# A change to a kernel

A Trainium2 kernel in raw Bass. Each change is traced through the code before it is run; then its result is given, and at the end why.

## The inputs

From the reference program:

~~~python
kernel_name = 'mk_decoder_preln_d2_seqx_r4_066f32'
~~~

The reference program's inputs, by name, type and shape:

~~~text
x: float32 [2, 512, 256]
ctx_1024: float32 [2, 1024, 256]
mask_Bx1x1xS2_if1: int32 [2, 1, 1, 1024]
L0_attn_norm_w: float32 [256]
L0_attn_r_w1: float32 [32, 256]
L0_attn_r_b1: float32 [32]
L0_attn_r_w2: float32 [3, 32]
L0_attn_r_b2: float32 [3]
L0_attn_in_proj_w: float32 [1160, 256]
L0_attn_conv_w: float32 [640, 4]
L0_attn_conv_b: float32 [640]
L0_attn_dt_bias: float32 [8]
L0_attn_A_log: float32 [8]
L0_attn_D_param: float32 [8]
L0_attn_gnorm_w: float32 [512]
L0_attn_out_proj_w: float32 [256, 512]
L0_xattn_wq: float32 [256, 256]
L0_xattn_bq: float32 [256]
L0_xattn_wk: float32 [256, 256]
L0_xattn_bk: float32 [256]
L0_xattn_wv: float32 [256, 256]
L0_xattn_bv: float32 [256]
L0_xattn_wo: float32 [256, 256]
L0_xattn_bo: float32 [256]
L0_ffn_w_router: float32 [256, 8]
L0_ffn_b_router: float32 [8]
L0_ffn_w1: float32 [8, 256, 512]
L0_ffn_b1: float32 [8, 512]
L0_ffn_w2: float32 [8, 512, 256]
L0_ffn_b2: float32 [8, 256]
L1_attn_proj_q: float32 [8, 256, 128]
L1_attn_proj_k: float32 [256, 128]
L1_attn_proj_v: float32 [256, 128]
L1_attn_proj_o: float32 [8, 256, 128]
L1_xattn_Wq: float32 [256, 256]
L1_xattn_Wkv: float32 [32, 256]
L1_xattn_Wc: float32 [256, 256]
L1_ffn_Wr: float32 [8, 256]
L1_ffn_W1: float32 [8, 256, 1024]
L1_ffn_b1: float32 [8, 1024]
L1_ffn_Wo: float32 [1024, 256]
L1_ffn_bo: float32 [256]
L1_ffn_gamma: float32 [256]
L1_ffn_beta: float32 [256]
~~~

## The kernel

This version passes the check below. Parts that the changes do not touch are left out, as marked.

~~~python
from contextlib import ExitStack
import concourse.bass as bass
from concourse import mybir
ALU = mybir.AluOpType
ACT = mybir.ActivationFunctionType
AX = mybir.AxisListType
F32 = mybir.dt.float32
BF16 = mybir.dt.bfloat16
I32 = mybir.dt.int32
U32 = mybir.dt.uint32
P = 128
B, S, D = 2, 512, 256
T = B * S
# ... lines 14 to 16 left out
KD = D // P
BANK = 512
# ... lines 19 to 40 left out
def inverse_deviations_gpsimd(pool, mhalf, mv, rstd, eps, var_ready, eps_added, rstd_ready):
    for b in range(B):
        tiles = slice(b * TB, (b + 1) * TB)
        pool.wait_ge(var_ready, b + 1)
        pool.tensor_scalar(rstd[:, tiles], mv[:, tiles, 1], eps, None, ALU.add).then_inc(eps_added, 1)
# ... lines 46 to 72 left out
class ExpertWeights:
    EXP = 8
# ... lines 75 to 77 left out
        self.F = 512 if self.first else 1024
# ... lines 79 to 85 left out
    def load_expert(self, eng, e):
        def cut(name):
            return self.A[self.pre + name][bass.ds(e, 1), :, :, :].rearrange("e p k f -> p (e k) f")
        F = self.F
        eng.dma_start(self.W1[:, :, bass.ds(e * F, F)], cut("w1")).then_inc(self.loaded, 16)
# ... lines 91 to 109 left out
def mamba_stage(nc, ctx, sh, A):
    HEADS, HD, DI, DS, TAPS = 8, 64, 512, 64, 4
# ... lines 112 to 115 left out
    PS, X, XN, XT, ident = sh.PS, sh.X, sh.XN, sh.XT, sh.ident
    stage = ExitStack()
    mhalf = sh.mhalf
    def sb(name, shape, dt=F32):
        return stage.enter_context(nc.sbuf_tensor("m_" + name, shape, dt))
    def sem(name):
        return ctx.enter_context(nc.semaphore("m_" + name))
# ... lines 123 to 142 left out
    dtr, ab, sp, dt = (sb(n, [HEADS, T]) for n in ("dtr", "ab", "sp", "dt"))
# ... lines 144 to 148 left out
    XH = area.take([P, MX, T])
    BC = sb("BC", [DS, 2, T])
# ... lines 151 to 154 left out
    E = [sb(f"E{n}", [P, 5 * BANK]) for n in range(2)]
# ... lines 156 to 164 left out
    proj_done, proj_taken = sem("proj_done"), sem("proj_taken")
# ... lines 166 to 187 left out
    with stage, nc.Block() as block:
        @block.sync
        def _(sp_):
            for dst, name in ((nw, "m_nw"), (rw1, "m_rw1"), (rw2, "m_rw2"), (rb1, "m_rb1"),
# ... lines 192 to 195 left out
                sp_.dma_start(dst[tuple(slice(None) for _ in dst.shape)], src).then_inc(small_in, 16)
# ... lines 197 to 200 left out
        def _(pool):
# ... lines 202 to 222 left out
            pool.tensor_tensor(base[:, :, :], base[:, :, :], XN[:, :, :], ALU.add).then_inc(base_ready, 1)
# ... lines 224 to 227 left out
            for n in range(B * MX):
# ... lines 229 to 231 left out
                pool.tensor_tensor(YG[:, m, cols], yt[n % 2], SZ[:, m, cols], ALU.mult).then_inc(yg_ready, 1)
# ... lines 233 to 236 left out
        def _(dve):
            c = Chain(dve, own_v)
            layernorm_vector(dve, c.link, X, XL, st6, mv, rstd, var_ready, rstd_ready, normed)
            for b in range(B):
                tiles = slice(b * TB, (b + 1) * TB)
                dve.wait_ge(squared, (b + 1) * TB)
                dve.tensor_scalar(rr[:, tiles], ms[:, tiles], 1.0 / D, RMS_EPS, ALU.mult, ALU.add).then_inc(ms_ready, 1)
            dve.wait_ge(small_in, 16 * NSMALL)
            for i in range(NT):
                dve.wait_ge(rms_ready, i // TB + 1)
                dve.scalar_tensor_tensor(out=XN[:, i, :], in0=XL[:, i, :], scalar=rms[:, i:i + 1],
                                         in1=nw[:, :], op0=ALU.mult, op1=ALU.mult).then_inc(xn_ready, 1)
# ... lines 249 to 265 left out
            dve.tensor_tensor(lg[:, :, :], lg[:, :, :], mxl[:, :].unsqueeze(2).to_broadcast([P, B, 3]),
                              ALU.subtract).then_inc(lg_ready, 1)
            for n, (what, _, rows, m) in enumerate(convs):
                w = cwbc[:, m, :] if what == "bc" else cwx[:, m, :]
                xc, cv = XC[n % 2], CV[n % 2]
                dve.wait_ge(proj_taken, 2 * (n + 2))
# ... lines 272 to 281 left out
                if n == 1:
# ... lines 283 to 287 left out
                    dve.tensor_scalar(TD[:, 1, :, :], PS[:, 2, NT * HEADS:2 * NT * HEADS].rearrange("p (i h) -> p i h", i=NT),
                                      -1.0, None, ALU.mult).then_inc(td_ready, 1)
# ... lines 290 to 294 left out
            dve.tensor_tensor(pmam[:, :], pr[:, :, 1], pr[:, :, 2], ALU.add).then_inc(pr_ready, 1)
            for n in range(B * TB):
# ... lines 297 to 299 left out
                dve.tensor_tensor(GT[:, b, o:o + P], GT[:, b, o:o + P], tri[:, :], ALU.mult).then_inc(g_ready, 1)
            for i in range(NT):
                dve.wait_ge(xh_mm, i + 1)
                dve.tensor_tensor(XD[:, i, :].rearrange("p (h c) -> p h c", h=HEADS),
                                  PS[:, 6 + i % 2, :].rearrange("p (h c) -> p h c", h=HEADS),
                                  TD[:, 0, i, :].unsqueeze(2).to_broadcast([P, HEADS, HD]),
                                  ALU.mult).then_inc(xd_ready, 1)
# ... lines 307 to 323 left out
            def gate(n):
# ... lines 325 to 330 left out
                dve.scalar_tensor_tensor(out=yt[n // 2 % 2], in0=XH[:, m, cols], scalar=Dv[:, m:m + 1],
                                         in1=PS[:, 2 + (n // 2) % 2, :], op0=ALU.mult, op1=ALU.add).then_inc(yt_ready, 1)
            def mean_squares(b):
                tiles = slice(b * TB, (b + 1) * TB)
                dve.wait_ge(ss_mm, b + 1)
                dve.tensor_scalar(gr[:, tiles], PS[:, 7, tiles], 1.0 / DI, GN_EPS, ALU.mult, ALU.add).then_inc(ms_ready, 1)
            def take_output(b):
# ... lines 338 to 341 left out
                for i in range(b * TB, (b + 1) * TB):
                    dve.wait_ge(out_mm, i + 1)
                    dve.scalar_tensor_tensor(out=X[:, i, :], in0=PS[:, out_bank(i), 0:D], scalar=gr[:, i:i + 1],
                                             in1=base[:, i, :], op0=ALU.mult, op1=ALU.add).then_inc(out_taken, 1)
# ... lines 346 to 358 left out
        def silu_of(act, n):
            if n >= len(convs):
                return
            what, _, rows, m = convs[n]
            bias = cbbc[:, m:m + 1] if what == "bc" else cbx[:, m:m + 1]
            dst = BC if what == "bc" else XH
            act.wait_ge(conv_ready, n + 1)
            act.activation(dst[:, m, :], CV[n % 2][0:rows, :, :], ACT.Silu, bias=bias).then_inc(silu_ready, 1)
        @block.scalar
        def _(act):
# ... lines 369 to 379 left out
            for n, (what, _, rows, m) in enumerate(mtiles):
                for b in range(B):
                    j = 2 * n + b
                    act.wait_ge(proj_done, j + 1)
                    src = PS[0:rows, 4 + j % 4, :]
                    if what == "dt":
                        dst = dtr[:, b * S:(b + 1) * S]
                        act.activation(dst, src, ACT.Identity, bias=hp[:, 0:1]).then_inc(proj_taken, 1)
                    elif what == "z":
                        act.activation(SZ[:, m, b * S:(b + 1) * S], src, ACT.Silu).then_inc(proj_taken, 1)
                    else:
# ... lines 391 to 395 left out
                        act.activation(XC[k % 2][0:rows, b, PAD:PAD + S], src, ACT.Copy).then_inc(proj_taken, 1)
                if what == "dt":
                    act.wait_ge(proj_taken, 2)
# ... lines 399 to 443 left out
        def _(pe):
# ... lines 445 to 447 left out
            for n, (what, col, rows, m) in enumerate(mtiles):
                for b in range(B):
                    j = 2 * n + b
                    pe.wait_ge(xT_ready, KD * B)
                    if j >= 4:
                        pe.wait_ge(proj_taken, j - 3)
# ... lines 454 to 456 left out
                    last.then_inc(proj_done, 1)
# ... lines 458 to 478 left out
            pe.wait_ge(proj_taken, 2 * len(mtiles))
# ... lines 480 to 529 left out
            for n in range(B * HEADS):
                b, h = divmod(n, HEADS)
                half = slice((h % 2) * HD, (h % 2 + 1) * HD)
# ... lines 533 to 557 left out
HEADS, HD = 16, 16
GH = 4
NG = HEADS // GH
UNITS = B * NG
VW = 32
# ... lines 563 to 569 left out
TAIL_ROWS = 3
# ... lines 571 to 573 left out
class Attention:
    LOADS = 7
    def __init__(self, nc, ctx, stage, PS, name, NK, KH, ident, identb):
        def sb(n, shape, dt=F32):
            return stage.enter_context(nc.sbuf_tensor(name + n, shape, dt))
        def sem(n):
            return ctx.enter_context(nc.semaphore(name + n))
        self.PS, self.ident, self.identb = PS, ident, identb
        self.NK, self.KT, self.C, self.KH = NK, NK // P, TB * NK // BANK, KH
# ... lines 583 to 605 left out
    def sync(self, sp, load, between, also=None):
# ... lines 607 to 616 left out
    def tensor(self, pe, between=None, meanwhile=None):
        PS, KT, C = self.PS, self.KT, self.C
        def scores(u, buf, rnd, c, j, first=False):
            qt, half = divmod(c, C // TB)
            if c == 0 and j == 0:
                pe.wait_ge(self.loaded[buf], (rnd + 1) * (16 * self.LOADS))
            if not (first and c == 0 and j < 2):
                pe.wait_ge(self.max_done, u * (GH * C) + (GH * c + j - 1))
            pe.matmul(PS[:, j % 2, :], self.Qs[buf][:, j, qt * P:(qt + 1) * P],
                      self.Ks[buf][:, j % self.KH, half * BANK:(half + 1) * BANK],
                      start=True, stop=True).then_inc(self.s_done, 1)
        def transposed_scores(u, buf, kt, p, first):
            if kt == 0 and p == 0:
                pe.wait_ge(self.q_ready, u * 2 + 2)
            if not (first and kt == 0):
                pe.wait_ge(self.exp_done, u * (2 * KT) + (2 * kt + p - 1))
            for j in (2 * p, 2 * p + 1):
                last = pe.matmul(PS[:, 2 + j, :], self.Ks[buf][:, j % self.KH, kt * P:(kt + 1) * P],
                                 self.Qs[buf][:, j, :], start=True, stop=True)
            last.then_inc(self.st_done, 1)
        def values(u, buf, kt, p, first=False):
            pe.wait_ge(self.exp_done, u * (2 * KT) + (2 * kt + p + 1))
            if kt == 0 and p == 0 and not first:
                pe.wait_ge(self.o_copied, u)
            for j in (2 * p, 2 * p + 1):
                last = pe.matmul(PS[32 * j:32 * j + 32, 6, :], self.Vs[buf][:, kt, j % self.KH, :],
                                 self.E[kt % 2][:, j, :], start=(kt == 0), stop=(kt == KT - 1),
# ... lines 644 to 657 left out
        def step(u, buf, nxt, first=False, last=False):
# ... lines 659 to 665 left out
            for kt in range(KT):
                for p in range(2):
                    if not last and kt > 0:
                        scores(u + 1, (buf + 1) % 3, nxt, kt, 2 * p)
                    transposed_scores(u, buf, kt, p, first)
                    if not last:
                        scores(u + 1, (buf + 1) % 3, nxt, kt, 2 + p if kt == 0 else 2 * p + 1)
                    if kt > 0:
                        values(u, buf, kt - 1, p, first)
                if kt == 1 and not first:
                    output_transposes(u - 1)
                if last:
                    meanwhile(pe, kt, KT)
        for c in range(C):
            for j in range(GH):
# ... lines 681 to 688 left out
    def vector(self, dve, between=None, meanwhile=None):
        PS, C = self.PS, self.C
        def maxima(u, c, heads=range(GH)):
            qt, half = divmod(c, C // TB)
            for j in heads:
                dve.wait_ge(self.s_done, u * (GH * C) + (GH * c + j + 1))
                dve.tensor_reduce(self.mx[:, qt, j, half:half + 1], PS[:, j % 2, :], AX.X,
                                  ALU.max).then_inc(self.max_done, 1)
        def negated(u, first=False):
            dve.wait_ge(self.max_done, (u + 1) * (GH * C))
# ... lines 699 to 706 left out
            dve.tensor_scalar(self.MT[:, :, :, 0], self.m[:, :, :], -1.0, None, ALU.mult).then_inc(self.m_final, 1)
            dve.wait_ge(self.m_final, u * 2 + 2)
            dve.scalar_tensor_tensor(out=self.MT[:, :, :, 1], in0=self.m[:, :, :], scalar=-1.0,
                                     in1=self.MT[:, :, :, 0], op0=ALU.mult,
                                     op1=ALU.subtract).then_inc(self.m_ready, 1)
        def tails(u, buf):
            dve.wait_ge(self.mT_done, u + 1)
            for j in (2, 3):
                last = dve.tensor_copy(self.Qs[buf][TAIL:ROWS, j, :],
                                       PS[32 * j:32 * j + TAIL_ROWS, 7, :].bitcast(BF16)[:, 0:S])
            last.then_inc(self.q_ready, 1)
        def normalise(u):
            src = PS[:, 7, :].rearrange("p (t j c) -> p t j c", t=TB, j=GH)
            dve.wait_ge(self.oT_done, u + 1)
            dve.reciprocal(self.rc[:, :, :], src[:, :, :, HD]).then_inc(self.own, 1)
            dve.wait_ge(self.own, u + 1)
            for qt in range(TB):
                last = dve.tensor_tensor(
                    self.Otok[:, bass.ds(u, 1), qt, :]
                    .rearrange("p u (j c) -> p (u j) c", j=GH),
                    src[:, qt, :, 0:HD], self.rc[:, qt, :].unsqueeze(2).to_broadcast([P, GH, HD]), ALU.mult)
# ... lines 728 to 753 left out
    def scalar(self, act):
        PS, KT = self.PS, self.KT
        def tails(u, buf):
            act.wait_ge(self.mT_done, u + 1)
            for j in (0, 1):
                last = act.activation(self.Qs[buf][TAIL:ROWS, j, :],
                                      PS[32 * j:32 * j + TAIL_ROWS, 7, :].bitcast(BF16)[:, 0:S], ACT.Copy)
            last.then_inc(self.q_ready, 1)
        def copy_output(u, last=False):
# ... lines 763 to 768 left out
        def step(u, buf, nxt, first=False, last=False):
            tails(u, buf)
            for kt in range(KT):
                for p in range(2):
                    act.wait_ge(self.st_done, u * (2 * KT) + (2 * kt + p + 1))
                    if not (first and kt < 2):
                        act.wait_ge(self.av_done, u * (2 * KT) + (2 * kt + p - 3))
                    act.activation(self.E[kt % 2][:, 2 * p:2 * p + 2, :], PS[:, 2 + 2 * p:4 + 2 * p, :],
                                   ACT.Exp, scale=0.25).then_inc(self.exp_done, 1)
                if kt == 0 and not first:
                    copy_output(u - 1)
        self.steps(act, step)
        copy_output(UNITS - 1, last=True)
class Splitter:
    def __init__(self, nc, ctx, space, name, dst, rows, n):
        self.F, self.R = [space[:, i, :] for i in range(2)], [space[:, 2 + i, :] for i in range(2)]
        self.dst, self.rows, self.n = dst, rows, n
        self.f_ready, self.p0_ready, self.r_ready, self.p1_ready, self.p2_ready = (
            ctx.enter_context(nc.semaphore(f"{name}{s}"))
            for s in ("f_ready", "p0_ready", "r_ready", "p1_ready", "p2_ready"))
    def buffer(self, dve, n):
        if n >= 2:
            dve.wait_ge(self.r_ready, n - 1)
        return self.F[n % 2][0:self.rows[n]]
    def scalar(self, act, lo, hi):
        for n in range(lo, hi + 1):
            if n < hi:
                act.wait_ge(self.f_ready, n + 1)
                act.activation(self.dst(n, 0), self.F[n % 2][0:self.rows[n]], ACT.Copy).then_inc(self.p0_ready, 1)
            if n > lo:
# ... lines 799 to 811 stand in the diff
def store_query_tails(sp, q_stack, qtail, done):
    sp.dma_start(q_stack[:, Q_DRAM - TAIL_ROWS:, :, :].rearrange("u r h n -> r u (h n)"),
                 qtail[:, :].unsqueeze(1).to_broadcast([TAIL_ROWS, UNITS, GH * S])).then_inc(done, 16)
def store_parts(sp, stack, order, parts, b, done):
    groups = NG // KD
    for slot, part in enumerate(order):
        for g in range(groups):
            dst = stack[b * NG:(b + 1) * NG, slot * HD:(slot + 1) * HD, :, :]
            dst = dst.rearrange("(m g) d h n -> g (d h) m n", m=KD)[g]
            src = parts(part)[g * GH * HD:(g + 1) * GH * HD, :, :]
            sp.dma_start(dst, src).then_inc(done, 16)
def load_unit(sp, at, q_stack, k_stack, values):
    def load(u, buf):
        for dst, src, runs in ((at.Ks[buf], k_stack, K_RUNS), (at.Qs[buf], q_stack, Q_RUNS)):
            for r, row in enumerate(runs):
                lo, hi = STACK_RUNS[r], STACK_RUNS[r + 1]
                sp.dma_start(dst[lo:hi, :, :], src[bass.ds(u, 1), row:row + hi - lo, :, :]
                             .rearrange("u r h n -> r (u h) n")).then_inc(at.loaded[buf], 16)
        sp.dma_start(at.Vs[buf][:, :, :, :],
                     values[:, bass.ds(u, 1), :, :, :].rearrange("p u t h c -> p (u t) h c")).then_inc(at.loaded[buf], 16)
    return load
class OutputProjection:
    def __init__(self, at, sh, sem, w, w_in, w_loads):
        self.at, self.sh, self.w, self.w_in, self.w_loads = at, sh, w, w_in, w_loads
        self.o_placed, self.oT_done, self.oT_ready, self.out_mm, self.out_taken = (
            sem("po_" + n) for n in ("o_placed", "oT_done", "oT_ready", "out_mm", "out_taken"))
    @staticmethod
    def bank(i):
# ... lines 840 to 849 left out
    def project(self, pe, tiles):
        for i in tiles:
# ... lines 852 to 855 left out
            for k in range(KD):
                last = pe.matmul(self.sh.PS[:, self.bank(i), 0:D], self.sh.XT[:, k, i * P:(i + 1) * P],
                                 self.w[:, k, :], start=(k == 0), stop=(k == KD - 1))
            last.then_inc(self.out_mm, 1)
    def tensor_meanwhile(self, pe, kt, KT):
        if kt == KT // 4:
            self.transposes(pe, 0)
        for n in range(2):
            if kt == KT // 2 + n:
# ... lines 865 to 868 left out
    def vector(self, dve, b):
        sh = self.sh
        dve.wait_ge(self.at.o_normed, (b + 1) * NG)
        dve.tensor_copy(sh.XN[:, b * TB:(b + 1) * TB, :].rearrange("p t (g c) -> p g t c", g=NG),
                        self.at.Otok[:, b * NG:(b + 1) * NG, :, :]).then_inc(self.o_placed, 1)
        for k in range(KD):
            dve.wait_ge(self.oT_done, b * KD + k + 1)
            dve.tensor_copy(sh.XT[:, k, b * S:(b + 1) * S], sh.PS[:, k, :]).then_inc(self.oT_ready, 1)
        for i in range(b * TB, (b + 1) * TB):
            dve.wait_ge(self.out_mm, i + 1)
            dve.tensor_tensor(sh.X[:, i, :], sh.X[:, i, :], sh.PS[:, self.bank(i), 0:D],
                              ALU.add).then_inc(self.out_taken, 1)
class Norm:
    def __init__(self, nc, ctx, stage, sh, name, eps=1e-05):
        def sb(n, shape):
            return stage.enter_context(nc.sbuf_tensor(name + n, shape, F32))
        self.sh, self.eps = sh, eps
        self.st6, self.mv, self.rstd = sb("st6", [P, NT, 6]), sb("mv", [P, NT, 2]), sb("rstd", [P, NT])
        self.own, self.var_ready, self.eps_added, self.rstd_ready, self.xn_ready, self.xT_done, self.xT_ready = (
            ctx.enter_context(nc.semaphore(name + n))
# ... lines 889 to 898 left out
    def scalar(self, act):
        for g in range(KD * B):
            b, k = divmod(g, KD)
            act.wait_ge(self.xT_done, g + 1)
            act.activation(self.sh.XT[:, k, b * S:(b + 1) * S], self.sh.PS[:, g, :], ACT.Copy).then_inc(self.xT_ready, 1)
def cross_stage(nc, ctx, sh, A):
    NK = 1024
    PS, X, XN, XT = sh.PS, sh.X, sh.XN, sh.XT
    stage = ExitStack()
    def sb(name, shape, dt=F32):
        return stage.enter_context(nc.sbuf_tensor("c_" + name, shape, dt))
    def sem(name):
        return ctx.enter_context(nc.semaphore("c_" + name))
# ... lines 912 to 914 left out
    VB = sb("VB", [P, UNITS, NK // P, GH, VW])
    at = Attention(nc, ctx, stage, PS, "c_a", NK, GH, sh.ident, sh.identb)
    ctxT = area.take([P, KD, B * NK])
    wq, wk, wv = (area.take([P, KD, D]) for _ in range(3))
    bq, bk = area.take([P, KD]), area.take([P, KD])
    bv = area.take([P, D])
    maski = at.E[0][:, :, :].rearrange("p j s -> p (j s)").bitcast(I32).rearrange("p (b n) -> p b n", b=B)
    ind = area.take([P, B, NK])
    ktc = area.take([TAIL_ROWS, 2])
    otok = at.Otok[0:TAIL_ROWS, :, :, :].rearrange("r u t c -> r (u t c)").bitcast(BF16)
    ktail = otok[:, 0:B * NK].rearrange("r (b n) -> r b n", b=B)
    KP = [area.take([P, B, KD, NK], BF16) for _ in range(3)]
    QP = [area.take([P, KD, T], BF16) for _ in range(3)]
    q_stack = nc.dram_tensor("c_q_stack", [UNITS, Q_DRAM, GH, S], BF16, kind="Internal").ap()
    k_stack = nc.dram_tensor("c_k_stack", [UNITS, K_DRAM, GH, NK], BF16, kind="Internal").ap()
    small_in, wv_in, wo_in, mask_in = (sem(n) for n in ("small_in", "wv_in", "wo_in", "mask_in"))
    ctx_in = [sem(f"ctx_in{b}") for b in range(B)]
    NSMALL = 6
    proj_done, proj_taken = sem("proj_done"), sem("proj_taken")
    ind_ready, tail_ready, tail_stored = sem("ind_ready"), sem("tail_ready"), sem("tail_stored")
    k_stored = [sem(f"k_stored{b}") for b in range(B)]
    q_stored = [sem(f"q_stored{b}") for b in range(B)]
    v_ones, xb_ready, qtail_set = sem("v_ones"), sem("xb_ready"), sem("qtail_set")
    NKC = B * KD * 2
    NV = B * NK // P
    NQC = B * KD
# ... lines 941 to 946 stand in the diff
            return KP[part][:, b, m, half * BANK:(half + 1) * BANK]
        b, m = divmod(n, KD)
        return QP[part][:, m, b * S:(b + 1) * S]
    sp_l = Splitter(nc, ctx, at.E[1][:, :, :], "c_s", dst, [P] * (NKC + NQC), NKC + NQC)
    projection = OutputProjection(at, sh, sem, wo, wo_in, 2)
    with stage, nc.Block() as block:
        @block.sync
        def _(sp):
            for d, name in ((wq, "c_wq"), (bq, "c_bq"), (wk, "c_wk"), (bk, "c_bk"), (ktc, "c_ktc"), (bv, "c_bv")):
                sp.dma_start(d[tuple(slice(None) for _ in d.shape)], A[name]).then_inc(small_in, 16)
            sp.dma_start(maski, A["mask"].unsqueeze(0).to_broadcast([P, B, NK])).then_inc(mask_in, 16)
            for b in range(B):
                sp.dma_start(ctxT[:, :, b * NK:(b + 1) * NK], A["ctxT"][:, :, b * NK:(b + 1) * NK]).then_inc(ctx_in[b], 16)
            sp.dma_start(wv[:, :, :], A["c_wv"]).then_inc(wv_in, 16)
            sp.dma_start(wo[:, :, :], A["c_wo"]).then_inc(wo_in, 16)
            sp.dma_start(bo[:, :], A["c_bo"]).then_inc(wo_in, 16)
            sp.wait_ge(qtail_set, 2)
            store_query_tails(sp, q_stack, at.qtail, tail_stored)
            sp.wait_ge(tail_ready, B)
            for b in range(B):
                for h in range(GH):
                    sp.dma_start(k_stack[b * NG:(b + 1) * NG, K_DRAM - TAIL_ROWS:, h, :].rearrange("u r n -> r u n"),
                                 ktail[:, b, :].unsqueeze(1).to_broadcast([TAIL_ROWS, NG, NK])).then_inc(tail_stored, 16)
            for b in range(B):
                sp.wait_ge(sp_l.p2_ready, (b + 1) * KD)
                store_parts(sp, q_stack, Q_ROWS, lambda part: QP[part][:, :, b * S:(b + 1) * S], b, q_stored[b])
            def store_k(b):
                sp.wait_ge(sp_l.p2_ready, NQC + (b + 1) * NKC // B)
# ... lines 975 to 987 stand in the diff
                weights.load_expert(sp, e)
        @block.gpsimd
        def _(pool):
            pool.memset(at.qtail[:, :], 0.0).then_inc(qtail_set, 1)
            nm.gpsimd(pool)
            pool.wait_ge(qtail_set, 1)
            pool.tensor_scalar(at.qtail[:, :], at.qtail[:, :], sh.query_tail[:, 0:1], None,
                               ALU.add).then_inc(qtail_set, 1)
            pool.wait_ge(qtail_set, 2)
            for g in range(UNITS):
                last = pool.memset(VB[:, g, :, :, HD:VW], 1.0)
            last.then_inc(v_ones, 1)
            sp_l.gpsimd(pool, 0, NKC + NQC)
            pool.wait_ge(wo_in, 32)
            pool.wait_ge(nm.xn_ready, B)
            for i in range(NT):
                last = pool.tensor_tensor(X[:, i, :], X[:, i, :], bo[:, :], ALU.add)
            last.then_inc(xb_ready, 1)
        @block.vector
# ... lines 1007 to 1039 stand in the diff
        @block.scalar
        def _(act):
            nm.scalar(act)
            sp_l.scalar(act, 0, NQC + NKC)
            act.wait_ge(sp_l.p2_ready, NQC + NKC)
            at.scalar(act)
        @block.tensor
# ... lines 1047 to 1083 stand in the diff
            projection.tensor(pe)
def shared_kv_stage(nc, ctx, sh, A):
    H, DK = 8, 128
    UN = B * H
    G = UN * TB
    LAG = 3
    STEPS = G + 2 * TB + LAG + 1
    def output_part(g):
        v, m = divmod(g - LAG, TB)
        return v - 1, m
    def projection_part(g):
        v, i = divmod(g - LAG - 1, TB)
        return v - 2, i
    PS, X, XN, XT = sh.PS, sh.X, sh.XN, sh.XT
    stage = ExitStack()
    def sb(name, shape, dt=F32):
        return stage.enter_context(nc.sbuf_tensor("s_" + name, shape, dt))
    def sem(name):
        return ctx.enter_context(nc.semaphore("s_" + name))
    nm = Norm(nc, ctx, stage, sh, "s_n")
    wq, wo = sb("wq", [P, H, KD, DK]), sb("wo", [P, H, D])
    wk, wv = sb("wk", [P, KD, DK]), sb("wv", [P, KD, DK])
    KTr, V = sb("KT", [P, T]), sb("V", [P, NT, DK])
    QT = [sb(f"QT{n}", [P, S]) for n in range(2)]
    NPB = LAG + 2
    Pr = [sb(f"Pr{n}", [P, S]) for n in range(NPB)]
# ... lines 1110 to 1119 left out
    with stage, nc.Block() as block:
        @block.sync
        def _(sp):
            sp.dma_start(wk[:, :, :], A["s_wk"]).then_inc(wkv_in, 16)
            sp.dma_start(wv[:, :, :], A["s_wv"]).then_inc(wkv_in, 16)
            sp.dma_start(wq[:, :, :, :], A["s_wq"]).then_inc(wq_in, 16)
# ... lines 1126 to 1129 left out
        def _(pool):
            nm.gpsimd(pool)
            for g in range(G):
# ... lines 1133 to 1135 left out
                pool.tensor_scalar(Pn[g % NPB][:, :], Pr[g % NPB][:, :], rs[:, g % NPB:g % NPB + 1], None,
                                   ALU.mult).then_inc(pn_ready, 1)
        @block.vector
        def _(dve):
# ... lines 1140 to 1146 left out
            def maximum(g):
# ... lines 1148 to 1152 left out
                dve.tensor_scalar(nmx[:, g % NPB:g % NPB + 1], mx[:, g % NPB:g % NPB + 1], -1.0, None,
                                  ALU.mult).then_inc(nmx_ready, 1)
# ... lines 1155 to 1159 left out
            def take_transposes(g):
                n, qt = divmod(g, TB)
# ... lines 1162 to 1166 left out
            def take_output(b):
                for bank in range(2):
                    dve.wait_ge(y_mm, (b + 1) * H)
                    i = b * TB + 2 * bank
                    dve.tensor_tensor(X[:, i:i + 2, :], X[:, i:i + 2, :],
                                      PS[:, 6 + bank, :].rearrange("p (i d) -> p i d", i=2),
                                      ALU.add).then_inc(y_taken, 1)
# ... lines 1174 to 1184 left out
        def _(act):
# ... lines 1186 to 1200 left out
            for g in range(STEPS):
                n, qt = divmod(g, TB)
# ... lines 1203 to 1214 left out
        def _(pe):
# ... lines 1216 to 1218 left out
            for b in range(B):
                for k in range(KD):
                    last = pe.matmul(PS[:, 4 + b, :], wk[:, k, :], XT[:, k, b * S:(b + 1) * S],
                                     start=(k == 0), stop=(k == KD - 1))
                last.then_inc(kv_mm, 1)
            for i in range(0, NT, 2):
# ... lines 1225 to 1227 left out
                for j in range(2):
                    for k in range(KD):
                        last = pe.matmul(PS[:, 4 + n % 4, j * DK:(j + 1) * DK], XT[:, k, (i + j) * P:(i + j + 1) * P],
                                         wv[:, k, :], start=(k == 0), stop=(k == KD - 1))
# ... lines 1232 to 1236 left out
            def query_part(n, k):
                b, h = divmod(n, H)
                if n >= 1 and k == 0:
                    pe.wait_ge(q_ready, n)
                last = pe.matmul(PS[:, 4, :], wq[:, h, k, :], XT[:, k, b * S:(b + 1) * S],
# ... lines 1242 to 1244 left out
            def scores(g):
                n, qt = divmod(g, TB)
# ... lines 1247 to 1269 left out
            def project(n, i):
                b, h = divmod(n, H)
# ... lines 1272 to 1282 left out
            for g in range(STEPS):
                n, qt = divmod(g, TB)
# ... lines 1285 to 1296 left out
class Context:
    def __init__(self, nc, ctx, A):
        def sb(n, shape):
            return ctx.enter_context(nc.sbuf_tensor("ctx_" + n, shape, F32))
        NK = A["h_ctxT"].shape[2]
        self.NKT = NK // P
        self.ctxT = sb("T", [P, KD, NK])
        self.w = sb("w", [P, KD, 2 * HD])
        self.kv = sb("kv", [P, self.NKT, 2 * HD])
        self.rows = nc.dram_tensor("ctx_rows", [NK, 2 * HD], F32, kind="Internal").ap()
        self.loaded, self.mm, self.ready, self.stored = (
            ctx.enter_context(nc.semaphore("ctx_" + n)) for n in ("loaded", "mm", "ready", "stored"))
        self.A = A
    def load(self, sp):
        sp.dma_start(self.w[:, :, :], self.A["h_wkv"]).then_inc(self.loaded, 16)
        sp.dma_start(self.ctxT[:, :, :], self.A["h_ctxT"]).then_inc(self.loaded, 16)
    def tensor(self, pe, bank):
        pe.wait_ge(self.loaded, 32)
        for t in range(self.NKT):
            for k in range(KD):
                last = pe.matmul(bank[:, t * 2 * HD:(t + 1) * 2 * HD], self.ctxT[:, k, t * P:(t + 1) * P],
                                 self.w[:, k, :], start=(k == 0), stop=(k == KD - 1), skip_group_check=True)
        last.then_inc(self.mm, 1)
    def vector(self, dve, bank):
        dve.wait_ge(self.mm, 1)
        dve.tensor_copy(self.kv[:, :, :], bank.rearrange("p (t c) -> p t c", t=self.NKT)).then_inc(self.ready, 1)
    def store(self, sp):
        sp.wait_ge(self.ready, 1)
        sp.dma_start(self.rows.rearrange("(t p) c -> p t c", p=P), self.kv[:, :, :]).then_inc(self.stored, 16)
def hard_cross_stage(nc, ctx, sh, A):
    NK = 1024
    PS, X, XN, XT = sh.PS, sh.X, sh.XN, sh.XT
    stage = ExitStack()
    def sb(name, shape, dt=F32):
        return stage.enter_context(nc.sbuf_tensor("h_" + name, shape, dt))
    def sem(name):
        return ctx.enter_context(nc.semaphore("h_" + name))
    nm = Norm(nc, ctx, stage, sh, "h_n")
    wc = sb("wc", [P, KD, D])
    VB = sb("VB", [P, UNITS, TB, 1, VW])
    at = Attention(nc, ctx, stage, PS, "h_a", S, 1, sh.ident, sh.identb)
    ctxT = sh.context.ctxT
    wq = sb("wq", [P, KD, D])
    QF = sb("QF", [P, KD, T])
    QP = [sb(f"QP{n}", [P, KD, T], BF16) for n in range(3)]
    KP = [sb(f"KP{n}", [HD, B, S], BF16) for n in range(3)]
    ktail = sb("ktail", [TAIL_ROWS, S], BF16)
    ktc = sb("ktc", [TAIL_ROWS, 1])
# ... lines 1345 to 1347 left out
    GM = sb("GM", [P, NT, 2 * HD])
    q_stack = nc.dram_tensor("h_q_stack", [UNITS, Q_DRAM, GH, S], BF16, kind="Internal").ap()
# ... lines 1350 to 1353 left out
    kT_mm, v_ones, v_ready, qtail_set = (sem(n) for n in ("kT_mm", "v_ones", "v_ready", "qtail_set"))
    tail_zero, tail_ready, tail_stored = (sem(n) for n in ("tail_zero", "tail_ready", "tail_stored"))
# ... lines 1356 to 1358 left out
    NQC = B * KD
    def dst(n, part):
        if n < NQC:
            b, m = divmod(n, KD)
            return QP[part][:, m, b * S:(b + 1) * S]
        return KP[part][:, n - NQC, :]
    LATER = 2
    spl = Splitter(nc, ctx, at.E[1][:, :, :], "h_s", dst, [P] * NQC + [HD] * B, NQC + B)
    projection = OutputProjection(at, sh, sem, wc, wc_in, 1)
    with stage, nc.Block() as block:
        @block.sync
        def _(sp):
            sp.dma_start(ktc[:, :], A["h_ktc"]).then_inc(small_in, 16)
            sp.dma_start(wq[:, :, :], A["h_wq"]).then_inc(w_in, 16)
# ... lines 1373 to 1375 left out
            def spread(rows, src):
                return rows[:, :, 0, :].rearrange("u r n -> r u n"), src.unsqueeze(1).to_broadcast([src.shape[0], rows.shape[0], S])
            sp.wait_ge(tail_ready, 1)
            d, src = spread(k_stack[:, K_DRAM - TAIL_ROWS:, :, :], ktail[:, :])
            sp.dma_start(d, src).then_inc(tail_stored, 16)
            for b in range(B):
                sp.wait_ge(spl.p2_ready, (b + 1) * KD)
                store_parts(sp, q_stack, Q_ROWS, lambda part: QP[part][:, :, b * S:(b + 1) * S], b, q_stored[b])
            def store_k(b):
                sp.wait_ge(spl.p2_ready, NQC + b + 1)
                for slot, part in enumerate(K_ROWS):
                    d, src = spread(k_stack[b * NG:(b + 1) * NG, slot * HD:(slot + 1) * HD, :, :], KP[part][:, b, :])
                    sp.dma_start(d, src).then_inc(k_stored[b], 16)
            def rest():
                store_k(1)
                sp.wait_ge(k_stored[1], 16 * len(K_ROWS))
                sp.wait_ge(q_stored[1], 16 * Q_STORES)
                sp.wait_ge(v_ready, B)
# ... lines 1394 to 1398 left out
            at.sync(sp, load_unit(sp, at, q_stack, k_stack, VB), rest)
        @block.gpsimd
        def _(pool):
            nm.gpsimd(pool)
            pool.memset(VB[:, :, :, :, :], 1.0).then_inc(v_ones, 1)
            pool.memset(at.qtail[:, :], 0.0).then_inc(qtail_set, 1)
            pool.wait_ge(qtail_set, 1)
            pool.wait_ge(v_ones, 1)
            pool.tensor_scalar(at.qtail[:, :], at.qtail[:, :], sh.query_tail[:, 0:1], None,
                               ALU.add).then_inc(qtail_set, 1)
            pool.memset(ktail[:, :], 0.0).then_inc(tail_zero, 1)
            pool.wait_ge(small_in, 16)
            pool.wait_ge(tail_zero, 1)
            pool.wait_ge(qtail_set, 2)
            pool.tensor_scalar(ktail[:, :], ktail[:, :], ktc[:, 0:1], None, ALU.add).then_inc(tail_ready, 1)
            pool.wait_ge(tail_ready, 1)
            spl.gpsimd(pool, 0, NQC)
            pool.wait_ge(sh.context.stored, 16)
            def find(b):
                for i in range(b * TB, (b + 1) * TB):
                    pool.wait_ge(row_ready, i + 1)
                    pool.indirect_dma_start(out=GM[:, i, :], out_offset=None, in_=sh.context.rows,
                                            in_offset=bass.IndirectOffsetOnAxis(ap=row[:, i:i + 1], axis=0),
                                            ).then_inc(found[b], 16)
            find(0)
            spl.gpsimd(pool, NQC, NQC + 1)
            find(1)
            spl.gpsimd(pool, NQC + 1, NQC + 2)
        @block.vector
        def _(dve):
            nm.vector(dve)
# ... lines 1430 to 1435 stand in the diff
                dve.wait_ge(sc_mm, i + 1)
                dve.max(top[:, i, :], PS[:, bank:bank + 2, :]).then_inc(top_ready, 1)
                dve.wait_ge(top_ready, i + 1)
                dve.max_index(idx[:, i, :], top[:, i, :],
                              PS[:, bank:bank + 2, :].rearrange("p h n -> p (h n)")).then_inc(idx_ready, 1)
                dve.wait_ge(idx_ready, i + 1)
                dve.tensor_scalar(row[:, i:i + 1], idx[:, i, 0:1], float(b * NK), None, ALU.add).then_inc(row_ready, 1)
            def take_found(b):
                dve.wait_ge(kT_mm, b + 1)
                dve.tensor_copy(spl.buffer(dve, NQC + b), PS[0:HD, 7, :]).then_inc(spl.f_ready, 1)
# ... lines 1446 to 1451 stand in the diff
            take_found(0)
            for i in range(TB + LATER, NT):
                best(i)
            at.vector(dve, between=lambda: take_found(1), meanwhile=lambda: projection.vector(dve, 0))
            projection.vector(dve, 1)
        @block.scalar
        def _(act):
            nm.scalar(act)
            for n in range(NQC):
                b, m = divmod(n, KD)
                act.wait_ge(spl.f_ready, n + 1)
                act.activation(QF[:, m, b * S:(b + 1) * S], spl.F[n % 2], ACT.Copy).then_inc(qf_ready, 1)
                spl.scalar(act, n, n + 1)
            spl.scalar(act, NQC, NQC + 1)
            spl.scalar(act, NQC + 1, NQC + 2)
            act.wait_ge(spl.p2_ready, NQC + B)
            at.scalar(act)
        @block.tensor
        def _(pe):
            nm.tensor(pe)
            pe.wait_ge(w_in, 16)
            pe.wait_ge(nm.xT_ready, KD * B)
            for n in range(NQC):
                b, m = divmod(n, KD)
                for k in range(KD):
                    last = pe.matmul(PS[:, 4 + n, :], wq[:, k, m * P:(m + 1) * P], XT[:, k, b * S:(b + 1) * S],
                                     start=(k == 0), stop=(k == KD - 1))
                last.then_inc(qf_mm, 1)
            def context_scores(i):
# ... lines 1481 to 1484 left out
                for half in range(2):
                    for k in range(KD):
                        c0 = b * NK + half * BANK
                        last = pe.matmul(PS[:, 2 * (i % 2) + half, :], QF[:, k, i * P:(i + 1) * P],
                                         ctxT[:, k, c0:c0 + BANK], start=(k == 0), stop=(k == KD - 1))
                last.then_inc(sc_mm, 1)
            def found_keys(b):
                pe.wait_ge(found[b], 16 * TB)
                pe.wait_ge(spl.f_ready, NQC + b)
                for i in range(TB):
                    last = pe.transpose(PS[0:HD, 7, i * P:(i + 1) * P], GM[:, b * TB + i, 0:HD], sh.ident[:, :])
# ... lines 1496 to 1502 left out
            def between():
                found_keys(1)
                pe.wait_ge(spl.f_ready, NQC + B)
            at.tensor(pe, between=between, meanwhile=projection.tensor_meanwhile)
            projection.tensor(pe)
def experts_stage(nc, ctx, sh, A, layer):
    first = layer == 0
    weights = sh.weights[layer]
    EXP, F, KF, pre = weights.EXP, weights.F, weights.KF, weights.pre
    NB1 = F // BANK
    PS, X, XN, XT = sh.PS, sh.X, sh.XN, sh.XT
    stage = ExitStack()
    def sb(name, shape, dt=F32):
        return stage.enter_context(nc.sbuf_tensor(pre + name, shape, dt))
    def sem(name):
        return ctx.enter_context(nc.semaphore(pre + name))
# ... lines 1519 to 1522 left out
    B1 = sb("B1", [P, EXP * F])
# ... lines 1524 to 1532 left out
    before = sb("before", [P, NT + 1, EXP])
# ... lines 1534 to 1542 left out
    Hs = [sb(f"H{n}", [P, F]) for n in range(2)]
# ... lines 1544 to 1571 left out
    def rows(t):
        return bass.ds(t * P, P)
    with stage, nc.Block() as block:
        @block.sync
        def _(sp):
# ... lines 1577 to 1580 left out
            sp.dma_start(B1[:, :], A[pre + "b1"].to_broadcast([P, EXP * F])).then_inc(b_in, 16)
# ... lines 1582 to 1587 left out
            def load(t, p):
                if not known_below(t, 2):
                    sp.wait_ge(xsT_mm, t - 1)
                sp.dma_start(Xs[p][:, :], xs[rows(t), :]).then_inc(xs_in[p], 16)
            def step(t, p):
# ... lines 1593 to 1595 left out
                sp.dma_start(ys[rows(t), :], Ys[p][:, :]).then_inc(stored[p], 16)
# ... lines 1597 to 1610 left out
        def _(pool):
# ... lines 1612 to 1619 left out
            if not first:
# ... lines 1621 to 1623 left out
                for i in range(NT):
                    last = pool.tensor_tensor(XN[:, i, :], XN[:, i, :], B2[:, :], ALU.add)
# ... lines 1626 to 1640 left out
        def _(dve):
# ... lines 1642 to 1659 left out
            if first:
                dve.tensor_tensor(lg[:, :, :], lg[:, :, :], top[:, :, 0:1].to_broadcast([P, NT, EXP]),
                                  ALU.subtract).then_inc(lg_ready, 1)
# ... lines 1663 to 1694 left out
            def hidden(t, p):
# ... lines 1696 to 1700 left out
                dve.tensor_tensor(Hs[p][:, :], PS[:, b0:b0 + NB1, :].rearrange("p h n -> p (h n)"),
                                  B1[:, bass.ds(e * F, F)], ALU.add).then_inc(h_sum, 1)
# ... lines 1703 to 1719 left out
            if first:
                for i in range(NT):
                    dve.wait_ge(gathered[i // TB], 16 * TB)
                    dve.scalar_tensor_tensor(out=X[:, i, :], in0=YG[:, i, :], scalar=prob[:, i:i + 1],
                                             in1=X[:, i, :], op0=ALU.mult, op1=ALU.add).then_inc(xb_ready, 1)
# ... lines 1725 to 1787 left out
        def _(pe):
# ... lines 1789 to 1825 left out
            def transpose_h(t, p):
# ... lines 1827 to 1832 left out
                for k in range(KF):
                    bank = 5 + p if first else 5 + k // TB
# ... lines 1835 to 1865 left out
def layouts(np, I):
# ... lines 1867 to 1872 left out
    def rows(v):
# ... lines 1874 to 1952 left out
def decoder(nc, A, out, stages=None):
    ctx = ExitStack()
    with ctx:
        sh = Shared()
        sh.PS = ctx.enter_context(nc.psum_tensor("PS", [P, 8, BANK], F32))
        sh.X = ctx.enter_context(nc.sbuf_tensor("X", [P, NT, D], F32))
        sh.XN = ctx.enter_context(nc.sbuf_tensor("XN", [P, NT, D], F32))
        sh.XT = ctx.enter_context(nc.sbuf_tensor("XT", [P, KD, T], F32))
        sh.mhalf = ctx.enter_context(nc.sbuf_tensor("mhalf", [P, NT], F32))
        sh.zero = ctx.enter_context(nc.sbuf_tensor("zero", [P, D], F32))
        sh.ident = ctx.enter_context(nc.sbuf_tensor("ident", [P, P], F32))
        sh.identb = ctx.enter_context(nc.sbuf_tensor("identb", [P, P], BF16))
        sh.query_tail = ctx.enter_context(nc.sbuf_tensor("query_tail", [TAIL_ROWS, 1], F32))
        sh.area = ctx.enter_context(nc.sbuf_tensor("area", [P, AREA], F32))
# ... lines 1967 to 1989 left out
~~~

## The check

Each version is built for the chip and then run in the instruction-level simulator with its race detector on. The run must end, and the outputs must be finite and agree with the reference within bounds. A version can fail by a data race, a semaphore race, a deadlock, NaN or inf, wrong values, a read of memory that it has not written, or a refusal by the build. The simulator fills memory that was never written with NaN and refuses most reads of bytes that still belong to an earlier tile.

## Change 1, to the kernel above

~~~diff
--- before.py
+++ after.py
@@ -799,13 +799,15 @@
                 act.wait_ge(self.r_ready, n)
                 act.activation(self.dst(n - 1, 1), self.R[(n - 1) % 2][0:self.rows[n - 1]],
                                ACT.Copy).then_inc(self.p1_ready, 1)
+    def rest(self, dve, n):
+        f, r = self.F[n % 2][0:self.rows[n]], self.R[n % 2][0:self.rows[n]]
+        dve.wait_ge(self.p0_ready, n + 1)
+        if n >= 2:
+            dve.wait_ge(self.p2_ready, n - 1)
+        dve.tensor_tensor(r, f, self.dst(n, 0), ALU.subtract).then_inc(self.r_ready, 1)
     def gpsimd(self, pool, lo, hi):
         for n in range(lo, hi):
-            f, r = self.F[n % 2][0:self.rows[n]], self.R[n % 2][0:self.rows[n]]
-            pool.wait_ge(self.p0_ready, n + 1)
-            if n >= 2:
-                pool.wait_ge(self.p2_ready, n - 1)
-            pool.tensor_tensor(r, f, self.dst(n, 0), ALU.subtract).then_inc(self.r_ready, 1)
+            r = self.R[n % 2][0:self.rows[n]]
             pool.wait_ge(self.p1_ready, n + 1)
             pool.tensor_tensor(self.dst(n, 2), r, self.dst(n, 1), ALU.subtract).then_inc(self.p2_ready, 1)
 K_STORES, Q_STORES = 2 * len(K_ROWS), 2 * len(Q_ROWS)
@@ -941,6 +943,10 @@
     def k_chunk(n):
         n -= NQC
         return n // 4, n // 2 % 2, n % 2
+    outputs = [("split", n) for n in range(NQC)]
+    for b in range(B):
+        outputs += [("split", NQC + b * NKC // B + c) for c in range(NKC // B)]
+        outputs += [("v", b * NV // B + t) for t in range(NV // B)]
     def dst(n, part):
         if n >= NQC:
             b, m, half = k_chunk(n)
@@ -975,13 +981,14 @@
                 store_parts(sp, k_stack, K_ROWS, lambda part: KP[part][:, b, :, :], b, k_stored[b])
             def rest():
                 store_k(1)
+                sp.wait_ge(proj_taken, NV)
                 sp.wait_ge(k_stored[1], 16 * K_STORES)
                 sp.wait_ge(q_stored[1], 16 * Q_STORES)
             store_k(0)
             sp.wait_ge(tail_stored, 16 * (1 + B * GH))
             sp.wait_ge(k_stored[0], 16 * K_STORES)
             sp.wait_ge(q_stored[0], 16 * Q_STORES)
-            sp.wait_ge(proj_taken, NV)
+            sp.wait_ge(proj_taken, NV // B)
             weights = sh.weights[0]
             at.sync(sp, load_unit(sp, at, q_stack, k_stack, VB), rest, also=lambda u: weights.load_expert(sp, u))
             for e in range(2):
@@ -1007,33 +1014,40 @@
         def _(dve):
             nm.vector(dve)
             dve.wait_ge(small_in, 16 * NSMALL)
-            for n in range(NQC):
-                b, m = divmod(n, KD)
-                dve.wait_ge(proj_done, n + 1)
+            def masks():
+                dve.wait_ge(mask_in, 16)
+                dve.tensor_scalar(ind[:, :, :], maski, 0.0, None, ALU.not_equal).then_inc(ind_ready, 1)
+                dve.wait_ge(ind_ready, 1)
+                for b in range(B):
+                    dve.tensor_scalar(ktail[:, b, :], ind[0:TAIL_ROWS, b, :], ktc[:, 0:1], ktc[:, 1:2], ALU.mult,
+                                      ALU.add).then_inc(tail_ready, 1)
+            for j, (what, n) in enumerate(outputs):
+                dve.wait_ge(proj_done, j + 1)
+                bank = PS[:, 4 + j % 4, :]
+                if what == "v":
+                    if n == 0:
+                        dve.wait_ge(v_ones, 1)
+                    b, kt = divmod(n, NK // P)
+                    dve.tensor_tensor(VB[:, b * NG:(b + 1) * NG, kt, :, 0:HD],
+                                      bank[:, 0:D].rearrange("p (g h c) -> p g h c", g=NG, h=GH),
+                                      bv[:, :].rearrange("p (g h c) -> p g h c", g=NG, h=GH),
+                                      ALU.add).then_inc(proj_taken, 1)
+                    continue
                 f = sp_l.buffer(dve, n)
-                dve.tensor_scalar(f, PS[:, 4 + n % 4, :], bq[:, m:m + 1], None, ALU.add).then_inc(sp_l.f_ready, 1)
-            dve.wait_ge(mask_in, 16)
-            dve.tensor_scalar(ind[:, :, :], maski, 0.0, None, ALU.not_equal).then_inc(ind_ready, 1)
-            dve.wait_ge(ind_ready, 1)
-            for b in range(B):
-                dve.tensor_scalar(ktail[:, b, :], ind[0:TAIL_ROWS, b, :], ktc[:, 0:1], ktc[:, 1:2], ALU.mult,
-                                  ALU.add).then_inc(tail_ready, 1)
-            for n in range(NQC, NQC + NKC):
-                b, m, half = k_chunk(n)
-                dve.wait_ge(proj_done, n + 1)
-                f = sp_l.buffer(dve, n)
-                dve.scalar_tensor_tensor(out=f, in0=PS[:, 4 + n % 4, :], scalar=bk[:, m:m + 1],
-                                         in1=ind[:, b, half * BANK:(half + 1) * BANK], op0=ALU.add,
-                                         op1=ALU.mult).then_inc(sp_l.f_ready, 1)
-            dve.wait_ge(v_ones, 1)
-            for t in range(NV):
-                n = NQC + NKC + t
-                b, kt = divmod(t, NK // P)
-                dve.wait_ge(proj_done, n + 1)
-                dve.tensor_tensor(VB[:, b * NG:(b + 1) * NG, kt, :, 0:HD],
-                                  PS[:, 4 + n % 4, 0:D].rearrange("p (g h c) -> p g h c", g=NG, h=GH),
-                                  bv[:, :].rearrange("p (g h c) -> p g h c", g=NG, h=GH),
-                                  ALU.add).then_inc(proj_taken, 1)
+                if n < NQC:
+                    m = n % KD
+                    dve.tensor_scalar(f, bank, bq[:, m:m + 1], None, ALU.add).then_inc(sp_l.f_ready, 1)
+                else:
+                    if n == NQC:
+                        masks()
+                    b, m, half = k_chunk(n)
+                    dve.scalar_tensor_tensor(out=f, in0=bank, scalar=bk[:, m:m + 1],
+                                             in1=ind[:, b, half * BANK:(half + 1) * BANK], op0=ALU.add,
+                                             op1=ALU.mult).then_inc(sp_l.f_ready, 1)
+                if n > 0:
+                    sp_l.rest(dve, n - 1)
+                if outputs[j + 1][0] == "v" or n == NQC + NKC - 1:
+                    sp_l.rest(dve, n)
             dve.wait_ge(xb_ready, 1)
             at.vector(dve, meanwhile=lambda: projection.vector(dve, 0))
             projection.vector(dve, 1)
@@ -1047,37 +1061,30 @@
         def _(pe):
             nm.tensor(pe)
             pe.wait_ge(small_in, 16 * NSMALL)
-            NF = NQC + NKC
-            def bank_free(j):
-                if 4 <= j < NF + 4:
-                    pe.wait_ge(sp_l.f_ready, j - 3)
-                elif j >= NF + 4:
-                    pe.wait_ge(proj_taken, j - 3 - NF)
-            for n in range(NQC):
-                b, m = divmod(n, KD)
-                if m == 0:
+            for j, (what, n) in enumerate(outputs):
+                bank = PS[:, 4 + j % 4, :]
+                if j >= 4:
+                    before, o = outputs[j - 4]
+                    pe.wait_ge(proj_taken if before == "v" else sp_l.f_ready, o + 1)
+                if what == "v":
+                    if n == 0:
+                        pe.wait_ge(wv_in, 16)
+                    for k in range(KD):
+                        last = pe.matmul(bank[:, 0:D], ctxT[:, k, n * P:(n + 1) * P], wv[:, k, :],
+                                         start=(k == 0), stop=(k == KD - 1))
+                elif n < NQC:
+                    b, m = divmod(n, KD)
                     pe.wait_ge(nm.xT_ready, KD * (b + 1))
-                bank_free(n)
-                for k in range(KD):
-                    last = pe.matmul(PS[:, 4 + n % 4, :], wq[:, k, m * P:(m + 1) * P], XT[:, k, b * S:(b + 1) * S],
-                                     start=(k == 0), stop=(k == KD - 1))
-                last.then_inc(proj_done, 1)
-            for n in range(NQC, NF):
-                b, m, half = k_chunk(n)
-                pe.wait_ge(ctx_in[b], 16)
-                bank_free(n)
-                for k in range(KD):
+                    for k in range(KD):
+                        last = pe.matmul(bank, wq[:, k, m * P:(m + 1) * P], XT[:, k, b * S:(b + 1) * S],
+                                         start=(k == 0), stop=(k == KD - 1))
+                else:
+                    b, m, half = k_chunk(n)
+                    pe.wait_ge(ctx_in[b], 16)
                     c0 = b * NK + half * BANK
-                    last = pe.matmul(PS[:, 4 + n % 4, :], wk[:, k, m * P:(m + 1) * P], ctxT[:, k, c0:c0 + BANK],
-                                     start=(k == 0), stop=(k == KD - 1))
-                last.then_inc(proj_done, 1)
-            pe.wait_ge(wv_in, 16)
-            for t in range(NV):
-                j = NF + t
-                bank_free(j)
-                for k in range(KD):
-                    last = pe.matmul(PS[:, 4 + j % 4, 0:D], ctxT[:, k, t * P:(t + 1) * P], wv[:, k, :],
-                                     start=(k == 0), stop=(k == KD - 1))
+                    for k in range(KD):
+                        last = pe.matmul(bank, wk[:, k, m * P:(m + 1) * P], ctxT[:, k, c0:c0 + BANK],
+                                         start=(k == 0), stop=(k == KD - 1))
                 last.then_inc(proj_done, 1)
             pe.wait_ge(proj_taken, NV)
             at.tensor(pe, meanwhile=projection.tensor_meanwhile)
@@ -1430,6 +1437,9 @@
             for n in range(NQC):
                 dve.wait_ge(qf_mm, n + 1)
                 dve.tensor_copy(spl.buffer(dve, n), PS[:, 4 + n, :]).then_inc(spl.f_ready, 1)
+                if n > 0:
+                    spl.rest(dve, n - 1)
+            spl.rest(dve, NQC - 1)
             def best(i):
                 b = i // TB
                 bank = 2 * (i % 2)
@@ -1446,6 +1456,7 @@
                 for g in range(NG):
                     last = dve.tensor_copy(VB[:, b * NG + g, :, 0, 0:HD], GM[:, b * TB:(b + 1) * TB, HD:2 * HD])
                 last.then_inc(v_ready, 1)
+                spl.rest(dve, NQC + b)
             for i in range(TB + LATER):
                 best(i)
             dve.wait_ge(v_ones, 1)
~~~

### Trace

1. The hunks, in order.
 - `Splitter`: `r = f - p0` moves from GpSimd to a new VectorE method `rest(dve, n)`. It waits `p0_ready` and `p2_ready` and increments `r_ready`. GpSimd keeps `p2 = r - p1`.
 - `outputs` list in `cross_stage`: query splits, then per batch the key splits and the value tiles.
 - Sync queue: `proj_taken` is awaited at `NV // B` first, and at `NV` inside `rest()`.
 - VectorE loop of `cross_stage`: one loop over `outputs` with banks `4 + j % 4`, `masks()` and calls of `sp_l.rest`.
 - TensorE loop of `cross_stage`: the same list, with bank-free waits on `proj_taken` or `f_ready`.
 - `hard_cross_stage` VectorE: `spl.rest` is called in the query loop, after it, and in `take_found`.

2. Numbers. B = 2, KD = D // P = 2, NK = 1024, so NKC = 8, NV = 16, NQC = 4. `outputs` is therefore split 0..3, split 4..7, v 0..7, split 8..11, v 8..15. That is 28 entries: j 0..7 are splits, 8..15 values, 16..19 splits, 20..27 values. `outputs[j + 1]` is evaluated only for splits, and the last split is j = 19, so no index leaves the list.

3. TensorE banks. For j = 4, `outputs[0]` is split 0, so the wait is `f_ready >= 1`. For j = 8..11 the waits are `f_ready >= 5..8`. For j = 12, `outputs[8]` is v 0: `proj_taken >= 1`. For j = 16, v 4: `proj_taken >= 5`. For j = 20, split 8: `f_ready >= 9`. Each waits for the VectorE read that empties the bank, and VectorE waits `proj_done >= j + 1`. The banks close. The inputs keep their waits: `wv_in` at v 0, `ctx_in[b]` for keys (before values of the same batch), `xT_ready` for queries.

4. Values and masks. v 0 waits `v_ones >= 1`, which GpSimd raises before `sp_l.gpsimd`, so no cycle arises there. `masks()` runs at n = 4, before the first read of `ind`, and `ind_ready` is awaited before `ktail`. That wait also precedes the first key read of `ind`. This place closes.

5. Sync. At `proj_taken >= 8`, VB of batch 0 is complete, since v 0..7 come first. Batch 1 is covered by `wait_ge(proj_taken, NV)` in `rest()`, which also waits for the other stores of batch 1. Where `Attention.sync` calls `between` is in left-out lines, so its position is not decided here. The same callback already guards `k_stored[1]`.

6. Splitter on VectorE, first trips of the cross loop. n = 0: `buffer` has no wait, f(0) is written to F[0], `f_ready` = 1; `n > 0` is false. n = 1: f(1) into F[1], then `rest(0)`: `p0_ready >= 1`, write R[0], `r_ready` = 1. n = 2: `buffer` waits `r_ready >= 1`, f(2) into F[0], then `rest(1)`. n = 3: `buffer` waits `r_ready >= 2`; `rest(2)` waits `p2_ready >= 1`, so R[0] has been consumed by GpSimd, which itself waited for `p1_ready >= 1`. The reuse of F and R closes while each n is subtracted once. Operands are legal: fp32 and bf16 SBUF inputs, fp32 SBUF output, all starting at partition 0.

7. Is each n subtracted exactly once? At n = 7 (j = 7), `if n > 0: sp_l.rest(dve, n - 1)` gives `rest(6)`; `outputs[8][0] == "v"`, so `rest(7)` follows. `r_ready` is then 8. Next come eight value tiles, which `continue`. At n = 8 (j = 16) the line `if n > 0: sp_l.rest(dve, n - 1)` has no test for the entry before it, and so it calls `rest(7)` a second time. In all there are 13 calls for 12 chunks.

8. Does a wait order the second `rest(7)` behind the readers of R[1]? Its waits are `p0_ready >= 8` and `p2_ready >= 6`. The second covers chunks 0..5 only. The readers of R[1] for chunk 7 are ScalarE `activation(self.dst(7, 1), self.R[1])` and GpSimd `tensor_tensor(self.dst(7, 2), r, ...)`, signalled by `p1_ready` 8 and `p2_ready` 8. Could another path order them? The VectorE instructions in between wait on `proj_done`, `v_ones` (GpSimd, set before any chunk) and, in `buffer(8)`, `r_ready >= 7`. TensorE in between waits on `proj_taken`, `f_ready` and load semaphores. None follows from the chunk 7 readers.

9. How do the two meet in time? `Splitter.scalar` at n = 8 waits `f_ready >= 9`, copies F[0] into p0(8), then waits `r_ready >= 8` and reads R[1] into p1(7). `f_ready` reaches 9 at f(8), the VectorE instruction directly ahead of the second `rest(7)`. So p1(7) cannot run before f(8), and nothing delays the rewrite of R[1] until p1(7) is done. GpSimd's p2(7) comes later still, after `p1_ready >= 8`. The overwrite carries the same values, as F[1] still holds chunk 7, but the accesses to R[1] are unordered on every schedule.

10. The extra increment. After the second `rest(7)`, `r_ready` is 9 with R[0] not yet rewritten for chunk 8. ScalarE's wait `r_ready >= 9` for p1(8) then passes early, once p0(9) is issued, beside `rest(8)` writing R[0]. `buffer(10)` waits `r_ready >= 9` as well, but `rest(8)` precedes it on VectorE; on one engine that is queue order, with the semaphore now one step short of proving completion. So stale chunk 8 to 11 residues are possible too. All `r_ready` increments come from VectorE, so competing increments are not the issue.

11. `hard_cross_stage`. The loop over n = 0..3 calls `rest(0..2)`, then `rest(3)`, and `take_found(b)` calls `rest(4)` and `rest(5)`: once each. ScalarE's p0(4) follows `f_ready >= 5`, and `rest(4)` needs `p2_ready >= 3`, which GpSimd reaches in `spl.gpsimd(pool, 0, NQC)` before its later waits. No cycle shows.

12. Weighing. Nothing found blocks progress: surplus increments only let waits pass earlier. The earliest and certain fault is the unordered VectorE write of R[1] against the ScalarE and GpSimd reads of chunk 7; the early pass for chunk 8 is of the same kind, and wrong values would come after. A data race in the cross stage's splitter is the forecast.

Verdict before the run: it fails with a data race (chance of passing: 3 in 100).

### Result

The version failed with a data race.

~~~text
RaceCondition: Single-core race (core 0)
READ(c_aE1) without proper synchronization with prior op WRITE(c_aE1) which is DVE instruction #244, but this READ is only synchronized with DVE instructions through #243.
Prior Instruction I-1621 : DVE TensorTensor wait:S[c_sp2_ready]>=6 out=[dt.float32@c_aE1_set+1536:[[2048, 128], [1, 512]]] in=[dt.float32@c_aE1_set+512:[[2048, 128], [1, 512]], dt.bfloat16@area_set+17420:[[34320, 128], [1, 512]]] op=AluOpType.subtract  update:S[c_sr_ready]++1
Current Instruction I-2448 : ACT Activation wait:S[c_sr_ready]>=8 out=[dt.bfloat16@area_set+21516:[[34320, 128], [1, 512]]] in=[dt.float32@c_aE1_set+1536:[[2048, 128], [1, 512]], 0, 1, 0] func=ActivationFunctionType.Copy  update:S[c_sp1_ready]++1
~~~

## Trying a fix

Steps 7 to 9 found it. DVE #244, waiting `c_sp2_ready >= 6` and writing `c_aE1` at +1536, is the second `rest(7)` on R[1]; the ACT read waiting `c_sr_ready >= 8` is p1(7). The added `if n > 0` needs a test that the preceding output was a split.

~~~diff
--- before.py
+++ after.py
@@ -1045,5 +1045,5 @@
                                              in1=ind[:, b, half * BANK:(half + 1) * BANK], op0=ALU.add,
                                              op1=ALU.mult).then_inc(sp_l.f_ready, 1)
-                if n > 0:
+                if n > 0 and outputs[j - 1][0] == "split":
                     sp_l.rest(dve, n - 1)
                 if outputs[j + 1][0] == "v" or n == NQC + NKC - 1:
~~~

At j = 16 the preceding entry is a value, so `rest(7)` runs once; j = 17 to 19 still produce `rest(8)` to `rest(11)`. Twelve calls give `r_ready` 12, and every wait keeps its meaning. No cycle appears, as f(8) needs only `r_ready >= 7`. The remaining risk is in left-out lines: the callback position in `Attention.sync` matters for batch 1. Passing is likely. Chance of passing: 87 in 100.

The patched version passed the check.

The run confirms that with the added test the check reports no race, deadlock or wrong value; the patched version was not run on a chip. The patch cures the fault: the second call is gone, so the surplus `r_ready` count goes too. It adds no wait and gives up nothing of the change. The printed calls in `hard_cross_stage` need no such test. The risk named in `Attention.sync` rested on left-out lines and did not show.

## Why change 1 failed

The deciding rule, from the message, is that a read must be synchronized with the conflicting write; a count met by an earlier call orders nothing against a repeated one. Before the change, GpSimd's loop subtracted each chunk once and waited for `p1_ready` before going on, so no rewrite of R could pass ScalarE's read. The Trainium skill's architecture page says engines run in parallel and synchronize only through semaphores, so the same two accesses are unordered on a chip. The repeated subtraction stores the values that R[1] already holds, so wrong values would have to come from the early wait of step 10 (not run).

The trace in hindsight. The forecast was right, and steps 7 to 9 decided it. The message settles which accesses to R[1] meet. It does not reach the early wait of step 10, which stays not run; the patched version lacks that fault, because it calls `rest` 12 times in the cross stage. Step 5 rested on the left-out body of `Attention.sync`, and the patched version keeps those waits.

To carry over. When a loop that subtracts the previous chunk is interleaved with other work and flushes early before it, list the calls per chunk across each boundary. A chunk handled twice can rewrite a buffer that is still being read, and it puts the ready count one ahead for later chunks.
